# A change to a kernel

A Trainium2 kernel in raw Bass. Each change is traced through the code before it is run; then its result is given, and at the end why.

## The inputs

From the reference program:

~~~python
kernel_name = 'mk_gnn_preln_d4_gnn_r8_b7fc9b'
~~~

The reference program's inputs, by name, type and shape:

~~~text
x: float32 [384, 1024]
src: int32 [6144]
dst: int32 [6144]
edge_type_5: int32 [6144]
edge_weight: float32 [6144]
L0_gnn_edge_type_weights: float32 [4]
L0_gnn_wq: float32 [1024, 1024]
L0_gnn_bq: float32 [1024]
L0_gnn_wk: float32 [1024, 1024]
L0_gnn_bk: float32 [1024]
L0_gnn_wv: float32 [1024, 1024]
L0_gnn_bv: float32 [1024]
L0_gnn_wiq: float32 [1024, 1024]
L0_gnn_biq: float32 [1024]
L0_gnn_wik: float32 [1024, 1024]
L0_gnn_bik: float32 [1024]
L0_gnn_wiv: float32 [1024, 1024]
L0_gnn_biv: float32 [1024]
L0_gnn_wo: float32 [1024, 1024]
L0_gnn_bo: float32 [1024]
L1_gnn_W1: float32 [1024, 1500]
L1_gnn_b1: float32 [1500]
L1_gnn_W2: float32 [1500, 1024]
L1_gnn_b2: float32 [1024]
L2_gnn_W_self0: float32 [1024, 1024]
L2_gnn_W_neigh0: float32 [1024, 1024]
L2_gnn_b0: float32 [1024]
L2_gnn_W_self1: float32 [1024, 1024]
L2_gnn_W_neigh1: float32 [1024, 1024]
L2_gnn_b1: float32 [1024]
L3_gnn_bias: float32 [1024]
~~~

## The kernel

This version passes the check below. Parts that the changes do not touch are left out, as marked.

~~~python
from contextlib import ExitStack
import concourse.bass as bass
from concourse import mybir
ALU = mybir.AluOpType
ACT = mybir.ActivationFunctionType
F32 = mybir.dt.float32
F32R = mybir.dt.float32r
I32 = mybir.dt.int32
BF16 = mybir.dt.bfloat16
F16 = mybir.dt.float16
P = 128
BANK = 512
EPS = 1e-5
FAR = -3.0e37
# ... lines 15 to 18 left out
def gnn_stack(nc, x, src, dst, etype, eweight, etw, wq, bq, wk, bk, wv, bv, wiq, biq, wik, bik, wiv, biv,
              wo, bo, w1, b1, w2, b2, wself0, wneigh0, sb0, wself1, wneigh1, sb1, b3, out):
    N, F = x.shape
    NT, KT = N // P, F // P
    E = src.shape[0]
    G = E // P
    MID = w1.shape[1]
    MT = -(-MID // P)
    LASTM = MID - (MT - 1) * P
    H = 16
    D = F // H
# ... lines 30 to 36 stand in the diff
    GU = BANK // P
    U_DUPS = G // GU
    assert G * GROUP_BITS + LOWEST < 254 and E % P == 0 and N == NT * P and D == 64 and KT == 8
    with ExitStack() as ctx:
        def sb(name, shape, dt=F32):
            return ctx.enter_context(nc.sbuf_tensor(name, shape, dt))
        def sem(name):
            return ctx.enter_context(nc.semaphore(name))
        x_sb = sb("x_sb", [P, NT, F])
        tmp = sb("tmp", [P, NT * F])
# ... lines 47 to 53 left out
        mask = sb("mask", [P, NT, N])
# ... lines 55 to 61 left out
        prob_own = sb("prob_own", [P, NT * N])
        cells_own = sb("cells_own", [P, 4 * N])
# ... lines 64 to 70 left out
        ROWS = dict(q=0, iq=8, k=16, ik=24, v=32, iv=40, mid=48, s0=48 + MT)
        NB = ROWS["s0"] + KT
        bias_rows = sb("bias_rows", [NB, P])
        bias = sb("bias", [P, NB])
# ... lines 75 to 85 left out
        nmx = sb("nmx", [P, AHEAD * NT])
        rs = sb("rs", [P, AHEAD * NT])
        rinv = sb("rinv", [P, AHEAD * NT])
        ones32 = sb("ones32", [P, P])
        part = sb("part", [P, 1])
        ps = ctx.enter_context(nc.psum_tensor("ps", [P, 8, BANK], F32))
        cells = [nc.dram_tensor(f"cells{c}", [N * N + P, CELL], F32, kind="Internal") for c in range(CHAINS)]
        tmp_n = tmp[:, :].rearrange("p (t f) -> p t f", t=NT)
        tmp_t = tmp[:, :].rearrange("p (k n) -> p k n", n=N)
        a_t = [t[:, :].rearrange("p (k n) -> p k n", n=N) for t in (a_hi, a_lo)]
        v_n = [t[:, :].rearrange("p (t f) -> p t f", t=NT) for t in (a_hi, a_lo)]
        b_t = [t[:, :].rearrange("p (k n) -> p k n", n=N) for t in (b_hi, b_lo)]
        b_n = [t[:, :].rearrange("p (t f) -> p t f", t=NT) for t in (b_hi, b_lo)]
        c_n = [c_act[:, j * NT * F:(j + 1) * NT * F].rearrange("p (t f) -> p t f", t=NT) for j in range(2)]
        q2 = [c_act[:, j * NT * F:(j + 1) * NT * F].rearrange("p (k n) -> p k n", n=N) for j in range(2)]
        k2 = [d_act[:, j * NT * F:(j + 1) * NT * F].rearrange("p (k n) -> p k n", n=N) for j in range(2)]
# ... lines 102 to 108 stand in the diff
        mask_tmp = [tmp[:, 2 * CELL * N:2 * CELL * N + N], tmp[:, 2 * CELL * N + N:2 * CELL * N + 2 * N],
                    cells_own[:, CELL * N:CELL * N + N]]
        brow = mask[:, :, :].rearrange("p t n -> p (t n)")[:, 0:F]
# ... lines 112 to 118 left out
        def unit_part(u, buf):
            if u == U_W2 - 1:
                return buf[:, u % SLOTS, :].rearrange("p (k c) -> p k c", c=P)[:, :, 0:LASTM]
# ... lines 122 to 127 stand in the diff
        def wait_normed(eng, n, t):
            if t < NORM_ACT[n]:
                eng.wait_ge(normed_act, sum(NORM_ACT[:n]) + t + 1)
# ... lines 131 to 136 left out
        def pair_out(i, t):
            return ps[:, 4 + (i * NT + t) % 4, 0:PAIR]
        def last_turn(t):
            return ps[:, LAST_TURN[t], 0:N].rearrange("p (k n) -> p k n", n=P)
        def as32(ap):
            return ap.bitcast(F32)
        def landings(u):
            return 16 * (QUADS * U_W1 // SLOTS + (u - U_W1) // SLOTS + 1)
        LAYER_IN = [a_t, b_t, a_t, b_t, a_t, b_t, q2]
        LAYER_OUT = [b_t, q2, b_t, k2, b_t]
        BIAS_COL = [ROWS[r] for r in ("q", "iq", "k", "ik", "v")]
        CONSTS = 10
        PARTS = [(t, slice(c, c + BANK)) for c in range(0, F, BANK) for t in range(NT)]
        FIRST_BANKS = (4, 5, 0, 1, 2, 3, 6, 7)
        TAKE_AT = (2, 4, 7)
        PAIR = 2 * P
        PAIRS = KT // 2
# ... lines 154 to 157 left out
        LAST_TURN, LAST_OUT = (6, 0, 2), (7, 1, 3)
# ... lines 159 to 199 left out
        mask_ready = sem("mask_ready")
        wedge_ready = sem("wedge_ready")
# ... lines 202 to 220 left out
        v_hi = sem("v_hi")
        v_lo = sem("v_lo")
        sc_up = sem("sc_up")
        sc_read = sem("sc_read")
        exp_done = sem("exp_done")
        rinv_ready = sem("rinv_ready")
        p_ready = sem("p_ready")
        pt_up = sem("pt_up")
# ... lines 229 to 234 stand in the diff
        x1_ready = sem("x1_ready")
        x2_ready = sem("x2_ready")
        x3_ready = sem("x3_ready")
# ... lines 238 to 258 left out
        def _(sp_):
# ... lines 260 to 262 left out
            def load_turned(L, o, s):
# ... lines 264 to 267 left out
                for a in range(QUADS):
                    part_ = slice(a * QW, (a + 1) * QW)
# ... lines 270 to 335 left out
        def _(eng):
# ... lines 337 to 342 left out
            eng.tensor_scalar(outside[:, :], iota_i[:, 0:1], -1.0, float(N * N), ALU.mult, ALU.add).then_inc(consts, 1)
# ... lines 344 to 350 left out
            eng.memset(as32(blank), 0.0).then_inc(blank_up, 1)
            eng.wait_ge(blank_up, 1)
            for c in range(CHAINS):
                eng.wait_ge(landed[1 if c == 0 else 3], 16 * QUADS)
                eng.dma_start(cells[c][:, :].rearrange("(p r) a -> p (r a)", p=P), as32(blank)).then_inc(blanked[c], 16)
# ... lines 356 to 360 left out
            def add_row(n, row):
                for t in range(NT):
                    wait_normed(eng, n, t)
                    eng.dma_start(x_sb[:, t, :], row.partition_broadcast(P), accum_op=ALU.add).then_inc(xb_added, 16)
# ... lines 365 to 367 left out
            eng.tensor_tensor(sp[:, 1, :], sp[:, 3, :], sp[:, 1, :], ALU.subtract).then_inc(soft_step, 1)
            for g in range(G):
# ... lines 370 to 375 left out
                eng.indirect_dma_start(cells[c][:, :], bass.IndirectOffsetOnAxis(place[:, g:g + 1], 0), rows[:, g, :], None,
                                       bounds_check=N * N + P - 1, oob_is_err=True,
                                       compute_op=ALU.add).then_inc(added[c], 16)
            tables = [d[0:N * N, :].rearrange("(t p m) a -> t p (m a)", p=P, m=N) for d in cells]
            strips = [slice(j * CELL * P, (j + 1) * CELL * P) for j in range(STRIPS)]
            for tiles in ((0, 1), (2,)):
                for c in range(CHAINS):
                    eng.wait_ge(added[c], 16 * (G // CHAINS))
                    for t in tiles:
                        if c:
                            eng.wait_ge(cells_read[t], 16 * STRIPS * c)
                        for m in strips:
                            if c:
                                eng.dma_start(cells_in[t][:, m], tables[c][t][:, m],
                                              accum_op=ALU.add).then_inc(cells_read[t], 16)
# ... lines 391 to 393 left out
            for t in range(NT):
                away = mask[:, t, :]
                link(eng.tensor_scalar(away, iota[:, :], -float(t * P), part[:, 0:1], ALU.add, ALU.is_equal))
                link(eng.tensor_scalar(away, away, -1.0, -FAR, ALU.add, ALU.mult))
            eng.wait_ge(soft_step, 3)
            link(eng.tensor_tensor(sp[:, 3, :], sp[:, 3, :], sp[:, 2, :], ALU.add))
            link(eng.tensor_scalar(sp[:, 3, :], sp[:, 3, :], 1.0 / SCALE, None, ALU.mult))
            for t in range(NT):
                eng.wait_ge(cells_read[t], 16 * STRIPS * CHAINS)
                cell = cells_in[t].rearrange("p (m a) -> p m a", a=CELL)
                away, (t2, t3) = mask[:, t, :], mask_tmp[:2]
# ... lines 405 to 407 left out
                for c in range(1, ETYPES):
                    link(eng.tensor_scalar(t3, kind, float(c << 23), sp[:, 3, c - 1:c], ALU.is_equal, ALU.mult))
                    link(eng.tensor_tensor(t2, t2, t3, ALU.add))
                link(eng.tensor_scalar(t3, cell[:, :, 1], 0.0, None, ALU.is_equal))
                link(eng.tensor_tensor(away, away, t3, ALU.mult))
# ... lines 413 to 423 stand in the diff
                eng.tensor_tensor(d, as32(d), ident[:, :], ALU.add).then_inc(adj_ready, 1)
            add_row(1, b2)
            eng.wait_ge(h_up, HALF * NT)
            for t in range(NT):
                d = adj[:, t, t * P:(t + 1) * P]
                eng.tensor_tensor(d, as32(d), ident[:, :], ALU.subtract).then_inc(adj_ready, 1)
            add_row(2, sb1)
            eng.wait_ge(brow_in, 16)
            for t in range(NT):
                wait_normed(eng, 3, t)
                for c in (slice(0, N), slice(N, F)):
                    eng.tensor_tensor(x_sb[:, t, c], x_sb[:, t, c], brow[:, c], ALU.add).then_inc(xb_ready, 1)
        @block.scalar
        def _(eng):
            def hi_of_unit(u, s, slot_free=True):
                if isinstance(u, int) and u >= U_W1:
# ... lines 440 to 443 left out
                    eng.activation(d, r, ACT.Copy).then_inc(w_hi, 1)
                else:
# ... lines 446 to 448 left out
                    eng.activation(ring_hi[:, s, :], flipped(s), ACT.Copy).then_inc(w_hi, 1)
            def norms(n):
# ... lines 451 to 455 left out
                for t in range(NT):
# ... lines 457 to 460 left out
                    if t < NORM_ACT[n]:
                        eng.wait_ge(coef_up, n * NT + t + 1)
                        eng.activation(normed(n, t), x_cols(n, t), ACT.Identity, scale=rstd[:, t:t + 1],
                                       bias=nshift[:, t:t + 1]).then_inc(normed_act, 1)
            def first_tiles_hi(dst):
                for t in range(NT):
                    if t < NT - 1:
# ... lines 468 to 471 left out
                        eng.activation(tmp_n[:, t, :], x_sb[:, t, :], ACT.Identity, scale=rstd[:, t:t + 1],
                                       bias=nshift[:, t:t + 1]).then_inc(normed_act, 1)
# ... lines 474 to 500 left out
            r = ROWS["mid"] + MT - 1
# ... lines 502 to 508 left out
            eng.activation(bias[:, :], ps[:, 7, 0:NB], ACT.Copy).then_inc(small_read, 1)
            eng.wait_ge(turned_small, 2)
            eng.activation(idx[:, :, :], ps[:, 6, 0:5 * G].rearrange("p (a g) -> p a g", a=5), ACT.Copy)\
# ... lines 512 to 516 left out
            def degree_rows():
                eng.wait_ge(deg_rows_up, 1)
                for j, row in enumerate((row_isd, row_inv)):
                    eng.activation(row[:, :], ps[:, j, 0:N], ACT.Copy).then_inc(deg_rows, 1)
            def take_cells(t):
                eng.wait_ge(cells_read[t], 16 * STRIPS * CHAINS)
                cell = cells_in[t].rearrange("p (m a) -> p m a", a=CELL)
                eng.activation(adj[:, t, :], cell[:, :, 1], ACT.Copy).then_inc(adj_raw, 1)
                eng.activation(wedge[:, t, :], cell[:, :, 2], ACT.Copy).then_inc(wedge_ready, 1)
            def softplus_steps():
# ... lines 527 to 529 left out
                eng.activation(sp[:, 2, :], sp[:, 1, :], ACT.Ln, bias=1.0).then_inc(soft_step, 1)
            def turned_out(L, u, o, s):
                eng.wait_ge(w_used, u + 1)
                src_ = ps[:, 4 + s % 2:5 + s % 2, 0:N]
                row = bass.ds(o + BIAS_COL[L], 1)
                eng.activation(LAYER_OUT[L][0][:, bass.ds(o, 1), :], src_, ACT.Identity,
                               bias=bias[:, row]).then_inc(acc_hi, 1)
            def v_out_hi(i, t):
                if t < NT - 1:
# ... lines 539 to 570 stand in the diff
                    for c in range(CHAINS):
                        eng.wait_ge(blanked[c], 16)
                if L == 0:
                    for o in range(KT):
                        hi_of_unit(o + 2, (o + 2) % SLOTS)
                        turned_out(L, o, o, o % SLOTS)
                elif L == 4:
# ... lines 578 to 583 left out
                elif L < 5:
# ... lines 585 to 588 left out
                else:
                    for i in range(PAIRS):
                        for j in range(2):
                            hi_of_unit(L * KT + 2 * i + 2 + j, (2 * i + 2 + j) % SLOTS)
                        if L == 6 and i == PAIRS - 1:
                            degree_rows()
                        if L == 5:
                            for t in range(NT):
                                v_out_hi(i, t)
# ... lines 598 to 606 stand in the diff
                    eng.wait_ge(m_lo, n - SLOTS + 1)
                b = ROWS["mid"] + o if n < MT else ROWS["s0"] + o
                t = tmp_t[0:rows, n % SLOTS, :]
                eng.activation(t, ps[0:rows, 4 + n % 2, 0:N], ACT.Relu, bias=bias[0:rows, b:b + 1]).then_inc(m_r, 1)
                eng.wait_ge(m_r, n + 1)
                eng.activation(dst[0][0:rows, o, :], t, ACT.Copy).then_inc(m_hi, 1)
            def aggregated_hi(n, dst):
                for k in range(KT):
                    eng.wait_ge(g_m, n + k + 1)
                    eng.activation(dst[0][:, k, :], tmp_t[:, k, :], ACT.Copy).then_inc(g_hi, 1)
# ... lines 617 to 625 left out
            def rows_hi(n, u_last, dst, scaled):
                for half in range(HALF):
                    for t in range(NT):
# ... lines 629 to 632 left out
                        d = dst[0][:, t, half * BANK:(half + 1) * BANK]
                        q = ps[:, 2 * t + half, :]
                        scale = col_isd[:, t:t + 1] if scaled else 1.0
                        eng.activation(d, q, ACT.Copy, scale=scale).then_inc(z_hi, 1)
# ... lines 637 to 640 left out
            aggregated_hi(KT, b_t)
            for o in range(KT):
                hi_of_unit(U_S0 + 2 * o + 2, (2 * o + 2) % SLOTS)
                relu_tile(MT + o, o, U_S0 + 2 * o + 1, k2)
                hi_of_unit(U_S0 + 2 * o + 3, (2 * o + 3) % SLOTS)
            eng.wait_ge(wedge_turned, NT)
            for k in range(NT):
                eng.activation(b_t[0][:, k, :], wedge[:, k, :], ACT.Copy).then_inc(wedge_hi, 1)
# ... lines 649 to 653 left out
            for t in range(NT):
# ... lines 655 to 657 left out
                if t < NORM_ACT[3]:
                    eng.wait_ge(coef_up, n + 1)
                    eng.activation(tmp_n[:, t, 0:N], x_sb[:, t, 0:N], ACT.Identity, scale=rstd[:, t:t + 1],
                                   bias=nshift[:, t:t + 1]).then_inc(normed_act, 1)
# ... lines 662 to 664 left out
        def _(eng):
# ... lines 666 to 739 left out
            eng.scalar_tensor_tensor(stage[:, 4 * P:5 * P], stage[:, 0:P], float(N), stage[:, P:2 * P],
                                     ALU.mult, ALU.add).then_inc(ids_flat, 1)
            def codes():
# ... lines 743 to 753 left out
                link(eng.tensor_tensor(w_left[:, :], w, shares[:, :, 1], ALU.subtract))
                link(eng.tensor_copy(shares[:, :, 2], w_left[:, :]))
                link(eng.tensor_tensor(w_left[:, :], w_left[:, :], shares[:, :, 2], ALU.subtract))
# ... lines 757 to 764 left out
            def fill_rows(u):
                g4 = slice(GU * u, GU * (u + 1))
                eng.wait_ge(keys_read, GU * (u + 1))
                link(eng.tensor_scalar(last_of[:, :], alike[:, g4], 1.0, None, ALU.is_equal))
                link(eng.scalar_tensor_tensor(moved[:, :], idx[:, 4, g4], outside[:, 0:1], last_of[:, :], ALU.subtract,
                                              ALU.mult))
                eng.tensor_scalar(place[:, g4], moved[:, :], outside[:, 0:1], None, ALU.add)
# ... lines 772 to 774 left out
                eng.tensor_reduce(rows[:, g4, 2], sums[:, :, 1:4], mybir.AxisListType.X, ALU.add).then_inc(rows_up, 1)
            def degrees():
                eng.wait_ge(deg_up, 1)
                dcol = ps[:, 7, 0:2 * NT].rearrange("p (t a) -> p t a", a=2)[:, :, 0]
                link(eng.tensor_scalar(col_isd[:, 0:NT], dcol, 1.0, None, ALU.add))
                eng.reciprocal(col_isd[:, 0:NT], col_isd[:, 0:NT]).then_inc(isd_sq, 1)
                link(eng.tensor_scalar(col_inv[:, 0:NT], dcol, 1.0, None, ALU.max))
                eng.reciprocal(col_inv[:, 0:NT], col_inv[:, 0:NT]).then_inc(deg_read, 1)
# ... lines 783 to 786 left out
            def turned_out(L, u, o, s):
                eng.wait_ge(acc_hi, u + 1)
                hi, lo = (LAYER_OUT[L][j][:, bass.ds(o, 1), :] for j in range(2))
# ... lines 790 to 829 stand in the diff
                        flip(u + 3, (u + 3) % SLOTS, 16 * QUADS * ((u + 3) // SLOTS + 1))
                        lo_of_unit(u + 2, (u + 2) % SLOTS)
                        turned_out(L, u, o, o % SLOTS)
# ... lines 833 to 838 left out
                elif L == 4:
# ... lines 840 to 846 left out
                elif L < 5:
# ... lines 848 to 853 left out
                else:
                    for i in range(PAIRS):
# ... lines 856 to 862 left out
                        if L == 5 and i == PAIRS - 2:
                            v = 6 * KT + 1
                            flip(v, v % SLOTS, 16 * QUADS * (v // SLOTS + 1), False)
                        for t in range(NT):
# ... lines 867 to 883 stand in the diff
                                else:
                                    eng.wait_ge(w_used, L * KT + 2 * i + 2)
                                if i == 0 and t == 0:
                                    eng.wait_ge(xb_added, 16 * NT)
                                eng.tensor_tensor(x_sb[:, t, c], pair_out(i, t), x_sb[:, t, c],
                                                  ALU.add).then_inc(x1_ready, 1)
                                eng.wait_ge(x1_ready, i * NT + t + 1)
                                part_stats(t, i, PAIR)
                                if i == PAIRS - 1:
                                    variance(t, NT * HALF + i * NT + t + 1, PAIRS)
# ... lines 894 to 903 left out
            def aggregated_lo(n, row, dst):
                eng.wait_ge(n_lo, (n // KT + 1) * len(PARTS))
                for k in range(KT + 1):
                    if k < KT:
                        eng.wait_ge(g_up, n + k + 1)
                        bank = FIRST_BANKS[k] if n == 0 else 6 + k % 2
                        eng.tensor_tensor(tmp_t[:, k, :], ps[:, bank, 0:N], row[:, :], ALU.mult).then_inc(g_m, 1)
                    if k:
                        eng.wait_ge(g_hi, n + k)
                        eng.tensor_tensor(dst[1][:, k - 1, :], tmp_t[:, k - 1, :], as32(dst[0][:, k - 1, :]),
                                          ALU.subtract).then_inc(g_lo, 1)
            def relu_lo(n, o, dst, rows=P):
                eng.wait_ge(m_hi, n + 1)
                eng.tensor_tensor(dst[1][0:rows, o, :], tmp_t[0:rows, n % SLOTS, :], as32(dst[0][0:rows, o, :]),
                                  ALU.subtract).then_inc(m_lo, 1)
# ... lines 919 to 930 left out
            def rows_lo(n, dst, scaled):
                for half in range(HALF):
                    for t in range(NT):
# ... lines 934 to 937 left out
                        if scaled:
                            last = eng.scalar_tensor_tensor(lo, q, col_isd[:, t:t + 1], as32(hi), ALU.mult,
                                                            ALU.subtract)
                        else:
                            last = eng.tensor_tensor(lo, q, as32(hi), ALU.subtract)
                        last.then_inc(z_lo, 1)
            def take_aggregated(b, blocks, half, t, col, ready):
                eng.wait_ge(h_up, blocks + b + 1)
                xs = x_sb[:, t, half * BANK:(half + 1) * BANK]
                eng.scalar_tensor_tensor(xs, ps[:, 6 + b % 2, :], col[:, t:t + 1], xs, ALU.mult,
                                         ALU.add).then_inc(ready, 1)
# ... lines 949 to 993 left out
            def last_lo(t):
# ... lines 995 to 1022 left out
        def _(eng):
            def mm3(out_, l, r, first, last):
                eng.matmul(out_, l[0], r[0], start=first, stop=False)
                eng.matmul(out_, l[1], r[0], start=False, stop=False)
                return eng.matmul(out_, l[0], r[1], start=False, stop=last)
            eng.wait_ge(consts, 3)
            def turn(n, tiles, norm):
                banks = TURN_BANKS[n // KT]
                for k in range(tiles):
                    if k >= len(banks):
                        eng.wait_ge(t_lo, n + k - len(banks) + 1)
                    for t in range(NT):
                        if k == 0:
                            wait_normed(eng, norm, t)
                        tr = eng.transpose(ps[:, banks[k % len(banks)], t * P:(t + 1) * P], tmp_n[:, t, k * P:(k + 1) * P],
                                           ident[:, :])
                    tr.then_inc(t_up, 1)
            turn(0, KT, 0)
            def small():
# ... lines 1042 to 1044 left out
                for j in range(5):
                    tr = eng.transpose(ps[:, 6, j * G:(j + 1) * G], stage[:, j * P:(j + 1) * P], ident[0:G, 0:G])
                tr.then_inc(turned_small, 1)
                eng.wait_ge(small_read, 2)
            def keys(u):
                if u >= 2:
                    eng.wait_ge(rows_up, u - 1)
                for j in range(GU):
                    g = GU * u + j
                    tr = eng.transpose(ps[:, 6 + u % 2, j * P:(j + 1) * P],
                                       idx[:, 4, g:g + 1].to_broadcast([P, P]), ident[:, :])
                tr.then_inc(keys_up, 1)
            def shares_of(u):
                eng.wait_ge(keys_read, GU * (u + 1))
                for j in range(GU):
                    mm = eng.matmul(ps[:, 6 + u % 2, 4 * j:4 * j + 4], same_key[:, u % 2, j, :],
                                    shares[:, GU * u + j, :], start=True, stop=True)
                mm.then_inc(shares_up, 1)
            def degrees():
                eng.wait_ge(adj_raw, NT)
                for t in range(NT):
                    for s in range(NT):
                        mm = eng.matmul(ps[:, 7, 2 * t:2 * t + 2], adj[:, s, t * P:(t + 1) * P],
                                        ones[:, 0:2], start=s == 0, stop=s == NT - 1)
                mm.then_inc(deg_up, 1)
            def degree_rows():
                eng.wait_ge(deg_ready, 1)
                eng.wait_ge(deg_read, 1)
                for j, col in enumerate((col_isd, col_inv)):
                    for t in range(NT):
                        tr = eng.transpose(ps[:, j, t * P:(t + 1) * P], col[:, t:t + 1].to_broadcast([P, P]),
                                           ident[:, :])
                tr.then_inc(deg_rows_up, 1)
            def turn_wedge():
                eng.wait_ge(wedge_ready, NT)
                for k in range(NT):
                    for t in range(NT):
                        tr = eng.transpose(ps[:, k, t * P:(t + 1) * P], wedge[:, t, k * P:(k + 1) * P], ident[:, :])
                tr.then_inc(wedge_up, 1)
            def ring(s, k, m=P):
                return [b[:, s, k * P:k * P + m] for b in (ring_hi, ring_lo)]
            def turned_unit(L, u, s, bank_free=True, x_split=False):
# ... lines 1087 to 1091 left out
                for k in range(KT):
                    if k == KT - 1 and L in (1, 3, 5):
                        eng.wait_ge(acc_free, L * KT)
                    if x_split:
# ... lines 1096 to 1108 stand in the diff
                        eng.wait_ge(pt_lo, (h - 1) * NT + j + 1)
# ... lines 1110 to 1125 stand in the diff
                eng.wait_ge(w_lo, u + 2)
                if i == 0:
# ... lines 1128 to 1134 stand in the diff
                        eng.wait_ge(deg_read, 1)
                        eng.wait_ge(isd_sq, 1)
                    if i * NT + t >= 4:
# ... lines 1138 to 1144 stand in the diff
                        mm.then_inc(v_up if L == 5 else y_up, 1)
                    else:
                        mm.then_inc(w_used, 2)
                    if L == 5 and i == 0 and t == 1:
                        degrees()
# ... lines 1150 to 1156 stand in the diff
                        u = L * KT + o
                        turned_unit(L, u, u % SLOTS, u >= 2, u == 0)
                        if u == 0:
# ... lines 1160 to 1164 left out
                elif L == 4:
                    for o in range(KT):
                        turned_unit(L, L * KT + o, o % SLOTS)
                elif L < 5:
# ... lines 1169 to 1171 left out
                else:
                    for i in range(PAIRS):
                        if L == 6 and i == PAIRS - 1:
                            eng.wait_ge(w_lo, U_W1)
                            degree_rows()
# ... lines 1177 to 1189 stand in the diff
                        eng.wait_ge(n_lo, parts + NT * (k // (KT // HALF) + 1))
                    if k >= 2:
                        eng.wait_ge(g_m, n + k - 1)
                    for s in range(NT):
                        for j in range(2):
                            mm = eng.matmul(ps[:, 6 + k % 2, 0:N], act[j][:, s, k * P:(k + 1) * P], adj[:, s, :],
                                            start=s == 0 and j == 0, stop=s == NT - 1 and j == 1)
                    mm.then_inc(g_up, 1)
            def aggregate_first(act):
                for s in range(NT):
                    for k in range(KT):
                        bank = FIRST_BANKS[k]
                        if k % (KT // HALF) == 0:
                            eng.wait_ge(n_lo, s * HALF + k // (KT // HALF) + 1)
                        if s == 0 and bank == 0:
                            eng.wait_ge(deg_rows, 2)
                        if s == 0 and bank >= 4:
                            eng.wait_ge(x1_ready, NT * PAIRS - 7 + bank)
                        for j in range(2):
                            mm = eng.matmul(ps[:, bank, 0:N], act[j][:, s, k * P:(k + 1) * P], adj[:, s, :],
                                            start=s == 0 and j == 0, stop=s == NT - 1 and j == 1)
                        if s == NT - 1:
                            mm.then_inc(g_up, 1)
            def first_units(act):
                eng.wait_ge(w_lo, U_W1 + 2)
                for k in range(KT):
                    eng.wait_ge(g_lo, k + 1)
                    for n in range(2):
                        if n == 1 and k == 0:
                            eng.wait_ge(g_m, 2)
                        mm = mm3(ps[:, 4 + n, 0:N], ring((U_W1 + n) % SLOTS, k), [b[:, k, :] for b in act], k == 0,
                                 k == KT - 1)
                        if k == KT - 1:
                            mm.then_inc(w_used, 1)
            def relu_unit(n, u, act, first, last, m=P, counts=None):
# ... lines 1225 to 1228 left out
                for k in range(KT):
                    if counts is not None:
                        eng.wait_ge(counts[0], counts[1] + k + 1)
                    mm = mm3(ps[0:m, 4 + n % 2, 0:N], ring(s, k, m), [b[:, k, :] for b in act],
                             first and k == 0, last and k == KT - 1)
                mm.then_inc(w_used, 1)
            def rows_layer(act, u0, tiles, lastrows, ready, up, bank_free):
                for k in range(tiles):
# ... lines 1237 to 1240 left out
                    for half in range(HALF):
                        for t in range(NT):
                            if k == 0:
                                bank_free(half * NT + t)
                            mm = mm3(ps[:, 2 * t + half, :], [a[0:r, k, t * P:(t + 1) * P] for a in act],
                                     [b[0:r, u % SLOTS, half * BANK:(half + 1) * BANK] for b in (ring_hi, ring_lo)],
                                     k == 0, k == tiles - 1)
                            if half * NT + t == HALF * NT - 1:
                                mm.then_inc(w_used, 1)
                            elif k == tiles - 1:
                                mm.then_inc(up, 1)
            def aggregate_rows(b, half, t, act, done):
                if b >= 2:
                    eng.wait_ge(done, b - 1)
                for s in range(NT):
                    for j in range(2):
                        mm = eng.matmul(ps[:, 6 + b % 2, :], adj[:, s, t * P:(t + 1) * P],
# ... lines 1258 to 1296 left out
            for k in range(RESIDENT):
                u = U_S1 + k
                eng.wait_ge(w_lo, u + 1)
                for half in range(HALF):
                    for t in range(NT):
                        if k == 0:
                            eng.wait_ge(z_lo, HALF * NT + half * NT + t + 1)
                        mm = mm3(ps[:, 2 * t + half, :], [a[:, k, t * P:(t + 1) * P] for a in k2],
# ... lines 1305 to 1310 left out
            def self_block(t, half):
                for k in range(RESIDENT, KT):
                    u = U_S1 + k
                    eng.wait_ge(w_lo, u + 1)
                    mm = mm3(ps[:, 2 * t + half, :], [a[:, k, t * P:(t + 1) * P] for a in k2],
# ... lines 1316 to 1368 left out
~~~

## The check

Each version is built for the chip and then run in the instruction-level simulator with its race detector on. The run must end, and the outputs must be finite and agree with the reference within bounds. A version can fail by a data race, a semaphore race, a deadlock, NaN or inf, wrong values, a read of memory that it has not written, or a refusal by the build. The simulator fills memory that was never written with NaN and refuses most reads of bytes that still belong to an earlier tile. The race detector takes semaphore waits and drains, with what follows from them, as order. Queue order serves between TensorE's matmuls and transposes, except in the row-tile case below; on another engine it does not order a compute instruction's write after an earlier compute instruction's read, whatever the distance. It also counts as data races, when nothing orders them, two engines on one PSUM bank and 32-partition quadrant, reads included; two matmuls from different row tiles of one tiling mode into one bank and quadrant; and two Pool instructions in which different Q7 cores both read or both write the same 16 partitions, the cores being counted from each operand's start partition. A wait on an engine's compute instruction covers its earlier compute instructions. Most reads of SBUF or PSUM bytes last written under another tensor's name are refused, padding included.

## Change 1, to the kernel above

~~~diff
--- before.py
+++ after.py
@@ -30,7 +30,7 @@
     SCALE = float(D) ** -0.5
     HALF = F // BANK
     SLOTS = 4
-    AHEAD = 3
+    AHEAD = 4
     CELL = 3
     CHAINS = 3
     STRIPS = N // P
@@ -102,7 +102,9 @@
         m_t = [t[:, 0:MT * N].rearrange("p (k n) -> p k n", n=N) for t in (c_act, d_act)]
         stage_i = mask[0:G, :, :].rearrange("p t n -> p (t n)").bitcast(I32)
         stage = wedge[0:G, :, :].rearrange("p t n -> p (t n)")
-        prob_tiles = [tmp[:, j * NT * N:(j + 1) * NT * N] for j in range(2)] + [prob_own[:, :]]
+        prob_tiles = [tmp[:, j * NT * N:(j + 1) * NT * N] for j in range(2)] \
+            + [prob_own[:, :], cells_own[:, 0:NT * N]]
+        heads_out = [tmp[:, (2 * NT + j) * N:(2 * NT + j + 1) * N] for j in range(2)]
         code = [wedge[:, 2, P + j * G:P + (j + 1) * G] for j in range(2)]
         blank = d_act[:, 0:(N * N + P) // P * CELL]
         cells_in = [tmp[:, 0:CELL * N], tmp[:, CELL * N:2 * CELL * N], cells_own[:, 0:CELL * N]]
@@ -122,6 +124,14 @@
             return buf[0:LASTM if u == U_S0 - 1 else P, u % SLOTS, :]
         def prob(h, t, c=slice(0, N)):
             return prob_tiles[h % AHEAD][:, t * N + c.start:t * N + c.stop]
+        def v_of(h, j):
+            per = H // 2
+            return v_n[h // per][:, j, h % per * P:(h % per + 1) * P]
+        def v_parts(i, t):
+            four = v_n[i // 2][:, t, i % 2 * BANK:(i % 2 + 1) * BANK].rearrange("p (g x c) -> p g x c", x=4, c=D)
+            return four[:, :, 0::3, :], four[:, :, 1:3, :]
+        def v_sums(i, t):
+            return pair_out(i, t).rearrange("p (g x c) -> p g x c", x=2, c=D)
         def stat(buf, h, t=None):
             c = h % AHEAD * NT
             return buf[:, c:c + NT] if t is None else buf[:, c + t:c + t + 1]
@@ -229,6 +239,9 @@
         pt_hi = sem("pt_hi")
         pt_lo = sem("pt_lo")
         pv_up = sem("pv_up")
+        o_sum = sem("o_sum")
+        last_hi = sem("last_hi")
+        last_lo = sem("last_lo")
         o_hi = sem("o_hi")
         o_lo = sem("o_lo")
         y_up = sem("y_up")
@@ -413,11 +426,29 @@
                 eng.tensor_tensor(away, away, t2, ALU.add).then_inc(mask_ready, 1)
                 eng.wait_ge(mask_ready, t + 1)
             add_row(0, bo)
-            for h in range(H):
+            def scale_probs(h):
                 for t in range(NT):
                     eng.wait_ge(rinv_ready, h + 1)
                     eng.tensor_scalar(prob(h, t), prob(h, t), stat(rinv, h, t), 1.0, ALU.mult,
                                       ALU.mult).then_inc(p_ready, 1)
+            def heads_hi(g):
+                eng.wait_ge(o_sum, 2 * g + 2)
+                eng.tensor_copy(q2[0][:, g, :], heads_out[g % 2]).then_inc(o_hi, 1)
+            def heads_lo(g):
+                eng.wait_ge(o_hi, g + 1)
+                eng.tensor_tensor(q2[1][:, g, :], heads_out[g % 2], as32(q2[0][:, g, :]),
+                                  ALU.subtract).then_inc(o_lo, 1)
+            scale_probs(0)
+            scale_probs(1)
+            for g in range(H // 2 - 1):
+                scale_probs(2 * g + 2)
+                if g:
+                    heads_hi(g - 1)
+                scale_probs(2 * g + 3)
+                if g:
+                    heads_lo(g - 1)
+            heads_hi(H // 2 - 2)
+            heads_lo(H // 2 - 2)
             eng.wait_ge(deg_up, 1)
             for t in range(NT):
                 d = adj[:, t, t * P:(t + 1) * P]
@@ -539,32 +570,29 @@
                     eng.wait_ge(v_up, i * (NT - 1) + t + 1)
                 else:
                     eng.wait_ge(w_used, 5 * KT + 2 * i + 2)
-                eng.activation(v_n[0][:, t, i * PAIR:(i + 1) * PAIR], pair_out(i, t), ACT.Copy).then_inc(v_hi, 1)
-            def exps(h):
-                for t in range(NT):
-                    eng.wait_ge(sc_read, h * NT + t + 1)
+                eng.activation(v_parts(i, t)[0], v_sums(i, t), ACT.Copy).then_inc(v_hi, 1)
+            def exp_of(h, t):
+                if h < H:
+                    eng.wait_ge(sc_read, 2 * (NT * (h // 2) + t) + h % 2 + 1)
                     eng.activation(prob(h, t), prob(h, t), ACT.Exp, bias=stat(nmx, h, t), scale=-1.0,
                                    accum_out=stat(rs, h, t)).then_inc(exp_done, 1)
-            def probs_hi(h, par):
+            def probs_hi(h):
                 for j in range(NT):
                     eng.wait_ge(pt_up, h * NT + j + 1)
-                    eng.activation(b_t[0][:, par * NT + j, :], ps[:, 3 + j, 0:N], ACT.Copy).then_inc(pt_hi, 1)
-            def heads_hi(h, pair, par):
-                r = slice(D * par, D * par + D)
-                eng.wait_ge(pv_up, h + 1)
-                b = ROWS["iv"] + pair
-                eng.activation(q2[0][r, bass.ds(pair, 1), :], ps[r, 6 + par:7 + par, 0:N],
-                               ACT.Identity, bias=bias[r, b:b + 1]).then_inc(o_hi, 1)
+                    eng.activation(b_t[0][:, h % 2 * NT + j, :], ps[:, 4 + j, 0:N], ACT.Copy).then_inc(pt_hi, 1)
             for L in range(len(TURNED)):
                 if L == 6:
-                    for h in range(H):
-                        if h:
-                            heads_hi(h - 1, (h - 1) // 2, (h - 1) % 2)
-                        if h + 1 < H:
-                            probs_hi(h + 1, (h + 1) % 2)
-                        if h + AHEAD < H:
-                            exps(h + AHEAD)
-                    heads_hi(H - 1, (H - 1) // 2, (H - 1) % 2)
+                    for g in range(H // 2):
+                        exp_of(2 * g + 2, 0)
+                        exp_of(2 * g + 2, 1)
+                        probs_hi(2 * g)
+                        exp_of(2 * g + 2, 2)
+                        exp_of(2 * g + 3, 0)
+                        exp_of(2 * g + 3, 1)
+                        probs_hi(2 * g + 1)
+                        exp_of(2 * g + 3, 2)
+                    eng.wait_ge(o_sum, H)
+                    eng.activation(q2[0][:, H // 2 - 1, :], heads_out[(H // 2 - 1) % 2], ACT.Copy).then_inc(last_hi, 1)
                 if L == 2:
                     softplus_steps()
                 if L == 3:
@@ -598,9 +626,8 @@
                                 if i == 0 and t == 2:
                                     isd_roots()
                                 if i == PAIRS - 1:
-                                    if t == NT - 1:
-                                        probs_hi(0, 0)
-                                    exps(t)
+                                    for h, s in (((0, 0), (0, 1)), ((0, 2), (1, 0), (1, 1), (1, 2)), ())[t]:
+                                        exp_of(h, s)
             def relu_tile(n, o, u, dst, rows=P):
                 eng.wait_ge(w_used, u + 1)
                 if n >= SLOTS:
@@ -790,40 +817,47 @@
                 src_ = ps[:, 4 + s % 2:5 + s % 2, 0:N]
                 eng.scalar_tensor_tensor(lo, src_, bias[:, bass.ds(o + BIAS_COL[L], 1)], as32(hi), ALU.add,
                                          ALU.subtract).then_inc(acc_free, 1)
-            def mask_scores(h):
-                for t in range(NT):
-                    eng.wait_ge(sc_up, h * NT + t + 1)
-                    eng.tensor_tensor_reduce(prob(h, t), ps[:, t, 0:N], mask[:, t, :], -SCALE, -FAR, ALU.add, ALU.min,
-                                             stat(nmx, h, t)).then_inc(sc_read, 1)
+            def mask_block(g, t):
+                if g < H // 2:
+                    for p in range(2):
+                        h, bank = 2 * g + p, 2 * ((NT * g + t) % 2) + p
+                        eng.wait_ge(sc_up, 2 * (NT * g + t) + p + 1)
+                        eng.tensor_tensor_reduce(prob(h, t), ps[:, bank, 0:N], mask[:, t, :], -SCALE, -FAR, ALU.add,
+                                                 ALU.min, stat(nmx, h, t)).then_inc(sc_read, 1)
             def row_sums(h):
-                eng.wait_ge(exp_done, h * NT + NT)
-                eng.reciprocal(stat(rinv, h), stat(rs, h)).then_inc(rinv_ready, 1)
-            def probs_lo(h, par):
+                if h < H:
+                    eng.wait_ge(exp_done, h * NT + NT)
+                    eng.reciprocal(stat(rinv, h), stat(rs, h)).then_inc(rinv_ready, 1)
+            def probs_lo(h):
                 for j in range(NT):
                     eng.wait_ge(pt_hi, h * NT + j + 1)
-                    eng.tensor_tensor(b_t[1][:, par * NT + j, :], ps[:, 3 + j, 0:N],
-                                      as32(b_t[0][:, par * NT + j, :]), ALU.subtract).then_inc(pt_lo, 1)
-            def heads_lo(h, pair, par):
-                r = slice(D * par, D * par + D)
-                eng.wait_ge(o_hi, h + 1)
-                b = ROWS["iv"] + pair
-                eng.scalar_tensor_tensor(q2[1][r, bass.ds(pair, 1), :], ps[r, 6 + par:7 + par, 0:N],
-                                         bias[r, b:b + 1], as32(q2[0][r, bass.ds(pair, 1), :]), ALU.add,
-                                         ALU.subtract).then_inc(o_lo, 1)
+                    eng.tensor_tensor(b_t[1][:, h % 2 * NT + j, :], ps[:, 4 + j, 0:N],
+                                      as32(b_t[0][:, h % 2 * NT + j, :]), ALU.subtract).then_inc(pt_lo, 1)
+            def head_sum(h):
+                g, r, o = h // 2, slice(h % 2 * D, h % 2 * D + D), slice(D - h % 2 * D, 2 * D - h % 2 * D)
+                eng.wait_ge(pv_up, h + 1)
+                if g >= 2:
+                    eng.wait_ge(o_lo, g - 1)
+                b = ROWS["iv"] + g
+                eng.scalar_tensor_tensor(heads_out[g % 2][r, :], ps[r, 7, 0:N], bias[r, b:b + 1], ps[o, 7, 0:N],
+                                         ALU.add, ALU.add).then_inc(o_sum, 1)
             for L in range(len(TURNED)):
                 if L == 6:
-                    row_sums(1)
-                    probs_lo(0, 0)
-                    for h in range(H):
-                        if h + 2 < H:
-                            row_sums(h + 2)
-                        if h + AHEAD < H:
-                            mask_scores(h + AHEAD)
-                        if h:
-                            heads_lo(h - 1, (h - 1) // 2, (h - 1) % 2)
-                        if h + 1 < H:
-                            probs_lo(h + 1, (h + 1) % 2)
-                    heads_lo(H - 1, (H - 1) // 2, (H - 1) % 2)
+                    for g in range(H // 2):
+                        probs_lo(2 * g)
+                        row_sums(2 * g + 2)
+                        if g:
+                            head_sum(2 * g - 1)
+                        mask_block(g + 2, 0)
+                        probs_lo(2 * g + 1)
+                        row_sums(2 * g + 3)
+                        mask_block(g + 2, 1)
+                        head_sum(2 * g)
+                        mask_block(g + 2, 2)
+                    head_sum(H - 1)
+                    eng.wait_ge(last_hi, 1)
+                    eng.tensor_tensor(q2[1][:, H // 2 - 1, :], heads_out[(H // 2 - 1) % 2],
+                                      as32(q2[0][:, H // 2 - 1, :]), ALU.subtract).then_inc(last_lo, 1)
                 if L < 2:
                     for o in range(KT):
                         u = L * KT + o
@@ -867,17 +901,25 @@
                             c = slice(i * PAIR, (i + 1) * PAIR)
                             if L == 5:
                                 eng.wait_ge(v_hi, i * NT + t + 1)
-                                eng.tensor_tensor(v_n[1][:, t, c], pair_out(i, t), as32(v_n[0][:, t, c]),
-                                                  ALU.subtract).then_inc(v_lo, 1)
-                                if i == 0 and t == 1:
-                                    degrees()
                                 if i == PAIRS - 1:
                                     if t == 0:
                                         eng.wait_ge(mask_ready, NT)
                                         eng.wait_ge(wedge_ready, NT)
-                                    mask_scores(t)
-                                    if t == 1:
+                                        mask_block(0, 0)
+                                        mask_block(0, 1)
+                                    elif t == 1:
+                                        mask_block(0, 2)
                                         row_sums(0)
+                                        mask_block(1, 0)
+                                    else:
+                                        row_sums(1)
+                                v_his, v_los = v_parts(i, t)
+                                eng.tensor_tensor(v_los, v_sums(i, t), as32(v_his), ALU.subtract).then_inc(v_lo, 1)
+                                if i == 0 and t == 1:
+                                    degrees()
+                                if i == PAIRS - 1 and t == NT - 1:
+                                    mask_block(1, 1)
+                                    mask_block(1, 2)
                             else:
                                 if t < NT - 1:
                                     eng.wait_ge(y_up, i * (NT - 1) + t + 1)
@@ -1096,13 +1138,18 @@
                         eng.wait_ge(t_lo, k + 1)
                     mm = mm3(ps[:, 4 + s % 2, 0:N], ring(s, k), [b[:, k, :] for b in LAYER_IN[L]], k == 0, k == KT - 1)
                 mm.then_inc(w_used, 1)
-            def scores(h):
-                r = slice(D * (h % 2), D * (h % 2) + D)
-                for t in range(NT):
-                    if h >= 1:
-                        eng.wait_ge(sc_read, (h - 1) * NT + t + 1)
-                    mm3(ps[:, t, 0:N], [q[r, h // 2, t * P:(t + 1) * P] for q in q2], [k[r, h // 2, :] for k in k2],
-                        True, True).then_inc(sc_up, 1)
+            def score_block(g, t):
+                if g < H // 2:
+                    n = NT * g + t
+                    if n >= 2:
+                        eng.wait_ge(sc_read, 2 * (n - 1))
+                    for j, (a, b) in enumerate(((0, 0), (1, 0), (0, 1))):
+                        for p in range(2):
+                            r = slice(D * p, D * p + D)
+                            mm = eng.matmul(ps[:, 2 * (n % 2) + p, 0:N], q2[a][r, g, t * P:(t + 1) * P],
+                                            k2[b][r, g, :], start=j == 0, stop=j == 2)
+                            if j == 2:
+                                mm.then_inc(sc_up, 1)
             def turn_probs(h):
                 for j in range(NT):
                     if h >= 1:
@@ -1110,16 +1157,17 @@
                     for t in range(NT):
                         if j == 0:
                             eng.wait_ge(p_ready, h * NT + t + 1)
-                        tr = eng.transpose(ps[:, 3 + j, t * P:(t + 1) * P], prob(h, t, slice(j * P, (j + 1) * P)),
+                        tr = eng.transpose(ps[:, 4 + j, t * P:(t + 1) * P], prob(h, t, slice(j * P, (j + 1) * P)),
                                            ident[:, :])
                     tr.then_inc(pt_up, 1)
-            def attend(h, par):
-                if h >= 2:
-                    eng.wait_ge(o_lo, h - 1)
+            def attend(h):
+                if h:
+                    eng.wait_ge(o_sum, h)
                 for j in range(NT):
                     eng.wait_ge(pt_lo, h * NT + j + 1)
-                    mm = mm3(ps[:, 6 + par, 0:N], [v[:, j, (h // 2) * P:(h // 2 + 1) * P] for v in v_n],
-                             [q[:, par * NT + j, :] for q in b_t], j == 0, j == NT - 1)
+                    for part in range(2):
+                        mm = eng.matmul(ps[:, 7, 0:N], v_of(h, j), b_t[part][:, h % 2 * NT + j, :],
+                                        start=j == 0 and part == 0, stop=j == NT - 1 and part == 1)
                 mm.then_inc(pv_up, 1)
             def pair(L, i):
                 u = L * KT + 2 * i
@@ -1128,7 +1176,7 @@
                     if L == 5:
                         eng.wait_ge(acc_free, L * KT)
                     else:
-                        eng.wait_ge(o_lo, H - 2)
+                        eng.wait_ge(o_lo, H // 2 - 1)
                 s = u % SLOTS
                 for t in range(NT):
                     if L == 5 and i * NT + t == 3:
@@ -1138,7 +1186,7 @@
                         eng.wait_ge(v_lo if L == 5 else x1_ready, i * NT + t - 3)
                     for k in range(KT):
                         if L == 6 and i == 0 and t == 0 and k == KT - 1:
-                            eng.wait_ge(o_lo, H)
+                            eng.wait_ge(last_lo, 1)
                         mm = mm3(pair_out(i, t), [b[:, k, t * P:(t + 1) * P] for b in LAYER_IN[L]],
                                  [b[:, s:s + 2, k * P:(k + 1) * P] for b in (ring_hi, ring_lo)], k == 0, k == KT - 1)
                     if t < NT - 1:
@@ -1150,7 +1198,8 @@
                     if L == 5 and i == PAIRS - 1:
                         if t == 0:
                             eng.wait_ge(w_lo, u + 4)
-                        scores(t)
+                        for g, n in (((0, 0), (0, 1)), ((0, 2), (1, 0)), ((1, 1), (1, 2)))[t]:
+                            score_block(g, n)
             for L in range(len(TURNED)):
                 if L < 2:
                     for o in range(KT):
@@ -1177,13 +1226,16 @@
                         pair(L, i)
                 if L == 5:
                     eng.wait_ge(v_lo, PAIRS * NT)
-                    turn_probs(0)
-                    for h in range(H):
-                        if h + AHEAD < H:
-                            scores(h + AHEAD)
-                        if h + 1 < H:
-                            turn_probs(h + 1)
-                        attend(h, h % 2)
+                    for g in range(H // 2):
+                        turn_probs(2 * g)
+                        score_block(g + 2, 0)
+                        if g:
+                            attend(2 * g - 1)
+                        turn_probs(2 * g + 1)
+                        score_block(g + 2, 1)
+                        attend(2 * g)
+                        score_block(g + 2, 2)
+                    attend(H - 1)
             def aggregate(n, act, parts):
                 for k in range(KT):
                     if k % (KT // HALF) == 0:
~~~

### Trace

**1. The hunks, in order.**
- `AHEAD = 4`: `prob` and `stat` slots become h % 4; `nmx`, `rs`, `rinv` widen from 9 to 12 columns.
- `prob_tiles` gains `cells_own[:, 0:NT*N]`; new `heads_out` in the tail of `tmp`.
- `v_of`, `v_parts`, `v_sums`: V is stored as 128-column blocks holding the hi and lo parts of one head.
- New semaphores `o_sum`, `last_hi`, `last_lo`.
- Pool: `scale_probs`, with `heads_hi` and `heads_lo` moved there.
- ScalarE: `v_out_hi` writes the split layout; `exp_of` replaces `exps`; `probs_hi` reads banks 4 to 6.
- VectorE: `mask_block`, `row_sums`, `probs_lo`, `head_sum`, and a last `last_lo` subtraction.
- VectorE in L 5: mask blocks are placed among the `v_lo` work.
- TensorE: `score_block` on banks 0 to 3, `turn_probs` on banks 4 to 6, `attend` on bank 7, and new waits in `pair`.
- TensorE: the head loop goes two heads per trip.

**2. Sizes.** F = 1024 from KT = 8. `LAST_TURN` and `TAKE_AT` give NT = 3, so N = 384. `tmp` has 3072 columns. Probability tiles 0 and 1 take 0:1152 and 1152:2304. `heads_out` takes 2304:2688 and 2688:3072. `cells_own` has 1536 columns and tile 3 takes 0:1152. Nothing overlaps or leaves its tensor. The statistics grow by 36 bytes per partition in all, too little to need a sum.

**3. Does tile 3 overwrite cells still in use?** `cells_own[:, 0:1152]` is `cells_in[2]`, read by Pool for the mask and by ScalarE in `take_cells(2)`. Before `mask_block(0, 0)` VectorE waits `mask_ready` NT and `wedge_ready` NT. The wedge copy follows the adjacency copy on ScalarE, and a wait covers the earlier ones. The same `mask_ready` wait covers `mask_tmp`, whose bytes `heads_out` reuses. Both are ordered.

**4. V layout.** For pair i, four heads need 512 columns: `v_n[i // 2][:, t, i % 2 * BANK : ...]`. Each group of four 64-column pieces is hi a, lo a, lo b, hi b. `0::3` selects the hi pieces and `1:3` the lo pieces. `v_of(0, j)` gives hi then lo and `v_of(1, j)` gives lo then hi. Even heads therefore put hi sums on rows 0:64, odd heads on 64:128, which agrees with `r` in `head_sum`. The indices are right.

**5. Score banks.** Block n uses banks 2(n%2) and 2(n%2)+1. For n = 2 TensorE waits `sc_read` 2, meaning both readers of block 0 are done; for n = 6 it waits 10, both readers of block 4. The row tiles at rows 0 and 64 write different banks, so no two row tiles share one. `sc_up` counts p = 0 then p = 1, as `mask_block` expects: for h = 1, t = 0 the value is 2.

**6. Do the L 5 waits form a cycle?** At i = 3, t = 1, VectorE does `mask_block(0, 2)` and then `row_sums(0)`, which needs `exp_done` 3. ScalarE has `exp_of(0, 2)` directly after `v_out_hi(3, 1)`, and needs `sc_read` 5 from the mask block just done. TensorE at t = 2 needs `v_lo` 8, already given. For `row_sums(1)`, `exp_done` 6 comes from exponentials at the same ScalarE step. No cycle is visible.

**7. Who protects a probability tile against its next head?** `mask_block(g + 2, t)` writes both heads 2g+4 and 2g+5. Their slots are those of heads 2g and 2g+1. For g = 0: head 4 writes tile 0, head 5 writes tile 1.

VectorE, trip 0: `probs_lo(0)`, `row_sums(2)`, `mask_block(2, 0)`, and only then `probs_lo(1)`. `probs_lo(0)` waits `pt_hi` 3, behind `pt_up` 3, so `turn_probs(0)` has finished reading tile 0. Head 4 is safe.

Head 5 writes `prob(5, 0)` = `tmp[:, 1152:1536]`, which is `prob(1, 0)`. Its wait is `sc_up` ≥ 2·(3·2+0)+1+1 = 14. TensorE has given 12 by the end of L 5, and `score_block(2, 0)` gives 13 and 14. The TensorE order is `turn_probs(0)`, `score_block(2, 0)`, `turn_probs(1)`. Thus 14 arrives before the transposes that read `prob(1, 0)`.

**8. Can another wait supply the missing order?** `row_sums(2)` waits `exp_done` 9. That follows `exp_of(2, 2)`, which ScalarE issues after `probs_hi(0)` and before `probs_hi(1)`; it implies only `pt_up` 3. `head_sum(2 * g - 1)` is absent at g = 0. `score_block(2, 0)` waits `sc_read` 10, from L 5. No VectorE wait so far reaches `p_ready` 4 to 6 or `pt_up` 4.

The other direction is open too: `turn_probs(1)` waits `pt_lo` 1, 2, 3 from `probs_lo(0)`, before the write, and `p_ready` 4 to 6 from Pool. Pool's `scale_probs(1)` waits only `rinv_ready` 2, from L 5, and reads and writes the same bytes. Head 5's write is unordered against both the Pool scaling and the TensorE transposes of head 1.

**9. A middle trip and the last.** At g = 3, `mask_block(5, 0)` writes head 11 into tile 3, that of head 7. `head_sum(5)` brings `pv_up` 6, from `attend(5)`, which TensorE issues before `turn_probs(7)`. The gap remains. At g = 5 head 15 meets head 11; at g = 6 and 7 the block is empty. The t = 1 and t = 2 blocks follow `probs_lo(2g+1)` and are ordered. Only t = 0 with p = 1 is exposed.

**10. `head_sum` operands.** It takes `ps[r, 7, 0:N]` and `ps[o, 7, 0:N]`, both tensor inputs from PSUM. The PSUM page of the Trainium skill allows a VectorE instruction at most one and says the second is read as zeros without an error. The lo-part product would then be lost on the chip. Whether this build refuses it is not shown by any printed line, and the skill names no refusal.

**11. Remaining head chain.** Bank 7: `attend(h)` waits `o_sum` h, so the earlier sum has read it. `heads_out[g % 2]`: `head_sum` for g ≥ 2 waits `o_lo` g−1, the last Pool reader of g−2. Pool's `heads_lo(5)` follows `scale_probs(15)`, whose `row_sums(15)` is in VectorE trip 6, before `head_sum(14)` asks for `o_lo` 6. No deadlock is seen. `last_lo` follows `last_hi`, which follows `o_sum` 16, and `pair` waits `last_lo` before its k = 7 read.

**12. Weighing.** The slot reuse is unordered whatever the timing, in trips g = 0 to 5, and first at head 5 over head 1. Wrong values could follow, but the detector should report the access first. The two PSUM inputs are a second fault; a build refusal there would come earlier, but nothing printed establishes it. The forecast is a data race on `tmp[:, 1152:1536]` between `mask_block(2, 0)` and `scale_probs(1)` or `turn_probs(1)`.

Verdict before the run: it fails with a data race (chance of passing: 4 in 100).

### Result

The version was refused by the build.

~~~text
AssertionError: scalar_tensor_tensor: in0 and in1 cannot both be in PSUM; an instruction reads at most one non-scalar input from PSUM (copy one to SBUF first)
  line 1418, in kernel: gnn_stack(nc, *args)
  line 691, in gnn_stack: @block.vector
  line 855, in _: head_sum(2 * g)
  line 842, in head_sum: eng.scalar_tensor_tensor(heads_out[g % 2][r, :], ps[r, 7, 0:N], bias[r, b:b + 1], ps[o, 7, 0:N],
~~~

## Trying a fix

Step 10 found the refused operands: `in0` is `ps[r, 7, 0:N]` and `in1` is `ps[o, 7, 0:N]`, at line 842 from `head_sum(2 * g)`. One must pass through SBUF. Step 7's unordered reuse by `mask_block(g + 2, 0)` is mended too. Behind the refusal lies a name clash, which an UnboundLocalError at line 863 showed: the VectorE block defines `def last_lo(t)` after the new head code, so `last_lo` is local there and has no value at `then_inc(last_lo, 1)`. The new semaphore needs another name. `last_hi` is renamed with it, because a like-named function in left-out ScalarE lines is likely.

~~~diff
--- before.py
+++ after.py
@@ -240,7 +240,8 @@
         pt_lo = sem("pt_lo")
         pv_up = sem("pv_up")
+        o_part = sem("o_part")
         o_sum = sem("o_sum")
-        last_hi = sem("last_hi")
-        last_lo = sem("last_lo")
+        heads_end_hi = sem("heads_end_hi")
+        heads_end_lo = sem("heads_end_lo")
         o_hi = sem("o_hi")
         o_lo = sem("o_lo")
@@ -593,5 +594,6 @@
                         exp_of(2 * g + 3, 2)
                     eng.wait_ge(o_sum, H)
-                    eng.activation(q2[0][:, H // 2 - 1, :], heads_out[(H // 2 - 1) % 2], ACT.Copy).then_inc(last_hi, 1)
+                    eng.activation(q2[0][:, H // 2 - 1, :], heads_out[(H // 2 - 1) % 2],
+                                   ACT.Copy).then_inc(heads_end_hi, 1)
                 if L == 2:
                     softplus_steps()
@@ -840,5 +842,7 @@
                     eng.wait_ge(o_lo, g - 1)
                 b = ROWS["iv"] + g
-                eng.scalar_tensor_tensor(heads_out[g % 2][r, :], ps[r, 7, 0:N], bias[r, b:b + 1], ps[o, 7, 0:N],
+                eng.tensor_copy(heads_out[g % 2][r, :], ps[o, 7, 0:N]).then_inc(o_part, 1)
+                eng.wait_ge(o_part, h + 1)
+                eng.scalar_tensor_tensor(heads_out[g % 2][r, :], ps[r, 7, 0:N], bias[r, b:b + 1], heads_out[g % 2][r, :],
                                          ALU.add, ALU.add).then_inc(o_sum, 1)
             for L in range(len(TURNED)):
@@ -849,6 +853,6 @@
                         if g:
                             head_sum(2 * g - 1)
+                        probs_lo(2 * g + 1)
                         mask_block(g + 2, 0)
-                        probs_lo(2 * g + 1)
                         row_sums(2 * g + 3)
                         mask_block(g + 2, 1)
@@ -856,7 +860,7 @@
                         mask_block(g + 2, 2)
                     head_sum(H - 1)
-                    eng.wait_ge(last_hi, 1)
+                    eng.wait_ge(heads_end_hi, 1)
                     eng.tensor_tensor(q2[1][:, H // 2 - 1, :], heads_out[(H // 2 - 1) % 2],
-                                      as32(q2[0][:, H // 2 - 1, :]), ALU.subtract).then_inc(last_lo, 1)
+                                      as32(q2[0][:, H // 2 - 1, :]), ALU.subtract).then_inc(heads_end_lo, 1)
                 if L < 2:
                     for o in range(KT):
@@ -1187,5 +1191,5 @@
                     for k in range(KT):
                         if L == 6 and i == 0 and t == 0 and k == KT - 1:
-                            eng.wait_ge(last_lo, 1)
+                            eng.wait_ge(heads_end_lo, 1)
                         mm = mm3(pair_out(i, t), [b[:, k, t * P:(t + 1) * P] for b in LAYER_IN[L]],
                                  [b[:, s:s + 2, k * P:(k + 1) * P] for b in (ring_hi, ring_lo)], k == 0, k == KT - 1)
~~~

The sum has one PSUM input, and `o_part` reaches h + 1 before the copied half is read. `probs_lo(2 * g + 1)` puts head 2g+1's readers before the slot's next write; TensorE needs that block read only at `score_block(g + 2, 2)`, so no cycle appears. Both new names are distinct from the helper. Bank 3's earlier users and left-out waits on `tmp` and `o_lo` remain the main risk. Chance of passing: 75 in 100.

The patched version passed the check.

The build, the run and the race detector accept the three mends together; no run tested the reorder or either rename alone, and the patched version was not run on a chip. The patch cures the fault and keeps the split V layout. It also puts head 2g+4's t = 0 mask write behind `probs_lo(2 * g + 1)`, though only head 2g+5 needed it. "One must pass through SBUF" is too strong: `attend` could sum both parts on the same rows. Renaming `last_hi` rested on a guess at left-out lines.

## Why change 1 failed

The rule that decides the case is in the message, and the Trainium skill's page on PSUM states the same limit: one tensor input from PSUM. Before the change, `mm3` accumulated all products on the head's own rows. `heads_lo` then took one PSUM input, and its other tensor came from `q2[0]` in SBUF.

Two more faults stood behind the refusal. A slot may be written for its next head only after a wait that follows the last readers of its present head. The old `mask_scores(h + AHEAD)` came after `probs_lo(h)`, in the trip before. In Python a name bound by a `def` anywhere in a function is local to all of it, so the outer semaphore `last_lo` could not be reached from the VectorE block.

On a chip. The build refuses this version, so no program exists and nothing reaches a chip.

The trace in hindsight. Step 10 found the pair of operands and the rule, yet left the refusal open. Step 12 then ranked the race first with "nothing printed establishes it". Step 12 did say that a refusal would come earlier, but it gave the refusal too little weight: the check says each version is built and then run, and lists a refusal by the build among the failures. An operand fault visible in one call needs no schedule, while a race can be reported only by a run. That should have put the operand fault first.

Steps 7 to 9 recount correctly: `sc_up` 14 arrives before `turn_probs(1)`, and head 5 reuses the slot of head 1. No run reported that race, because the refusal came first. In the patched version `probs_lo(2 * g + 1)` comes before `mask_block(g + 2, 0)`, and so do the transposes and, through `p_ready`, Pool's scaling.

Step 11 took `last_lo` for the semaphore in the VectorE block too. The printed `def last_lo(t)` on VectorE was not compared with it.

To carry over. When a change gives a VectorE instruction two tensor inputs, count those in PSUM, leaving out pointer scalars and the inputs of the `MATCH_VALUE_LOAD` pairs that the PSUM page excepts, and rank a count of two as a build refusal ahead of any race that needs a run. Compare each new name with the helpers defined in the block that uses it.
